# A change to a kernel

A Trainium2 kernel in raw Bass. Each change is traced through the code before it is run; then its result is given, and at the end why.

## The inputs

From the reference program:

~~~python
kernel_name = 'mk_gnn_ffn_d1_gnn_r8_36dc0c'
~~~

The reference program's inputs, by name, type and shape:

~~~text
x: float32 [1250, 1024]
src: int32 [40000]
dst: int32 [40000]
L0_gnn_W_self0: float32 [1024, 1024]
L0_gnn_W_neigh0: float32 [1024, 1024]
L0_gnn_b0: float32 [1024]
L0_gnn_W_self1: float32 [1024, 1024]
L0_gnn_W_neigh1: float32 [1024, 1024]
L0_gnn_b1: float32 [1024]
L0_ffn_W_fc: float32 [4096, 1024]
L0_ffn_W_proj: float32 [1024, 4096]
~~~

## The kernel

This version passes the check below. Parts that the changes do not touch are left out, as marked.

~~~python
from contextlib import ExitStack
import concourse.bass as bass
from concourse import mybir
F32 = mybir.dt.float32
F32R = mybir.dt.float32r
BF16 = mybir.dt.bfloat16
F16 = mybir.dt.float16
I32 = mybir.dt.int32
ALU = mybir.AluOpType
ACT = mybir.ActivationFunctionType
AX = mybir.AxisListType
ds = bass.ds
NODES, D, F, EDGES = 1250, 1024, 4096, 40000
P = 125
CHUNKS = EDGES // P
GROUP = 4
GROUPS = CHUNKS // GROUP
T = 128
TILES = (NODES + T - 1) // T
PADDED = TILES * T
LAST_ROWS = NODES - (TILES - 1) * T
KD = D // 128
HALF = 512
WINDOW = 32
SHIFT = 5
WINDOWS = PADDED // WINDOW
WINDOW_COLS = WINDOW * TILES
PER_TILE = T // WINDOW
FIRST_WINDOW = 7 * PER_TILE
COUNT_TILES = 1
SET = 3
# ... lines 32 to 38 stand in the diff
LN_STEPS = 9
SAFE_GROUPS = 8.0
assert SAFE_GROUPS * GROUP * P <= 4095
# ... lines 42 to 47 left out
GROUPS_OF_TILES = ((0, 6, ((0, 384), (384, 384))), (6, 4, ((0, 3 * T + LAST_ROWS),)))
Y_START = 16
ADDED = (2 * GROUPS_OF_TILES[0][1] * BLOCKS, 2 * GROUPS_OF_TILES[1][1] * (BLOCKS - 1))
LIF_STEPS = 3 * (STEPS - 1) + 2
# ... lines 52 to 74 stand in the diff
            w_fc, w_proj, out):
    with ExitStack() as ctx:
        def sem(name):
            return ctx.enter_context(nc.semaphore(name))
# ... lines 79 to 103 left out
        ident = put("ident", [128, 128], F32)
# ... lines 105 to 133 left out
        counts_tile, edge_col, iota, zero_w, current, src_hot, key_hot, dist = put_from(
# ... lines 135 to 187 left out
        bank = ctx.enter_context(nc.psum_tensor("bank", [128, 8, HALF], F32))
        constants = sem("constants")
        rows_in = sem("rows_in")
        edges_in = sem("edges_in")
        edge_steps = sem("edge_steps")
        edge_cols_ready = sem("edge_cols_ready")
        bounds_turned = sem("bounds_turned")
        range_ready = sem("range_ready")
        min_spread = sem("min_spread")
        held_ready = sem("held_ready")
        held_summed = sem("held_summed")
        many_steps = sem("many_steps")
        many_ready = sem("many_ready")
        table_loaded = sem("table_loaded")
        current_ready = sem("current_ready")
# ... lines 203 to 206 left out
        key_hot_ready = [sem(f"key_hot_ready{s}") for s in range(3)]
        hot_used = [sem(f"hot_used{s}") for s in range(3)]
        counts_summed = sem("counts_summed")
        counts_copied = sem("counts_copied")
        at_stored = sem("at_stored")
# ... lines 212 to 218 stand in the diff
        ln_std = sem("ln_std")
        row_ready = sem("row_ready")
# ... lines 221 to 268 left out
        SPIKE_STAGES = [[(half, 0)] * (half < LAST_HALVES) + [(h, (step + 1) // 2) for h, step in stage if step % 2 == 1]
# ... lines 270 to 272 left out
            return (lif_a, lif_b)[t % 2][:, half % 2 * HALF:(half % 2 + 1) * HALF]
        def half_of(tiles, half):
# ... lines 275 to 283 stand in the diff
            return xt[n % 2][:, h, 4 * q:4 * q + 4, :]
        def turned(l, n):
            return TILES * l + n
        def wait_taken(engine, u):
            if A0 <= u < G0:
                engine.wait_ge(pair_taken, u + 1)
            elif G0 <= u < A1:
                engine.wait_ge(row_ready, turned(1, u - G0) + 1)
            elif A1 <= u < G1:
                engine.wait_ge(pair_taken, u + 1 - TILES)
            else:
                engine.wait_ge(x1_ready, u - G1 + 1)
        def two_banks(u):
            return bank[:, 2 * (u % 2):2 * (u % 2) + 2, :]
        def range_registers(engine, name):
            return [engine.alloc_register(f"{name}_{end}{j}") for j in range(2) for end in ("first", "end")]
        def load_ranges(engine, registers, w):
            engine.load(registers, window_range[0:1, ds(2 * w, 4)])
# ... lines 302 to 307 stand in the diff
            w_dram = [v.rearrange("(k p) n -> k p n", p=128) for v in (w_neigh0, w_self0, w_neigh1, w_self1)]
            EDGE_PARTS = ((0, 112), (112, P))
            def x_rows(n):
                return x[n * T:n * T + rows_of(n), :]
            def load_w(phase, k):
                if phase > 0:
                    if k < 2:
                        sp.wait_ge(w_low, w_lows(phase - 1, k))
                    elif k < KD - 1:
                        sp.wait_ge(w_used, (KD - 1) * (phase - 1) + k + 1)
                    else:
                        sp.wait_ge(pair_done, 2 * ((A0, S0, A1)[phase - 1] + TILES))
                sp.dma_start(raw_w(k), w_dram[phase][k]).then_inc(w_in[k], 16)
            def load_x(n):
                if n >= 2:
                    sp.wait_ge(row_ready, turned(0, n - 2) + 1)
                sp.dma_start(rows[n % 2][0:rows_of(n), :], x_rows(n)).then_inc(x_in[n % 2], 16)
# ... lines 325 to 339 left out
            def store_part(stage, p):
                if stage == S0:
                    wait_taken(sp, S0 + p)
# ... lines 343 to 355 left out
            def load_at(stage, n):
                sp.wait_ge(pair_done, 2 * (stage + n - 1 if n >= 2 or stage == G0 else G0 + TILES))
# ... lines 358 to 374 stand in the diff
                if n == 1:
                    load_w(1, 0)
                    load_w(1, 1)
# ... lines 378 to 380 left out
                if n in A0_STORES:
                    store_counts(A0_STORES.index(n))
            for k in range(2, KD):
                load_w(1, k)
            for p in range(TILES):
                if p + 1 < TILES and p >= 1:
# ... lines 387 to 394 stand in the diff
            sp.wait_ge(at_stored, 16 * TILES)
            for j in range(2):
                sp.dma_start(at_raw[j][:, :, :], at_dram[j]).then_inc(at_in[j], 16)
            store_part(S0, TILES - 1)
# ... lines 399 to 450 left out
            def store_x2(n):
                sp.wait_ge(row_low, 2 * turned(2, n) + 2)
                c = (n - n0 // T) * T
                for h in (HI, LO):
                    sp.dma_start(x2_dram[:, :, h, c:c + T], xt[n % 2][:, h, :, :].bitcast(F32)).then_inc(x2_stored[n % 2], 16)
            sp.wait_ge(w_low, w_lows(3, KD - 1))
            load_fc(0, 0, 0, after_first=False)
            load_fc(1, 1, 1, after_first=False)
            for n in range(TILES):
                if n >= 1:
# ... lines 461 to 465 left out
                    if n - 1 >= n0 // T:
                        store_x2(n - 1)
            sp.wait_ge(pair_done, 2 * (G1 + TILES - 1))
            load_pr(0, 0, 0, after_first=False)
            sp.wait_ge(pair_done, 2 * (G1 + TILES))
            load_pr(1, 1, 1, after_first=False)
# ... lines 472 to 480 stand in the diff
                        load_fc(F_TILES * g + 2 * i + q, q, 2 * i + q)
                        load_pr(F_TILES * g + 2 * i + q, q, 2 * i + q)
# ... lines 483 to 491 left out
        def _(pool):
            nc.gpsimd.memset(ident[:, :], 0.0).then_inc(constants, 1)
            for first, base_value in ((window_first, 0), (window_next, WINDOW)):
                nc.gpsimd.iota(first[:, :, :], pattern=[[WINDOW, WINDOWS], [0, GROUP]], base=base_value,
                               channel_multiplier=0, allow_small_or_imprecise_dtypes=True).then_inc(constants, 1)
            pool.wait_ge(constants, 1)
# ... lines 498 to 504 left out
            nc.gpsimd.iota(iota[:, :], pattern=[[1, WINDOW_COLS]], base=0, channel_multiplier=0,
                           allow_small_or_imprecise_dtypes=True).then_inc(constants, 1)
            nc.gpsimd.memset(zero_w[:, :], 0.0).then_inc(constants, 1)
            nc.gpsimd.memset(edge_col[:, :, CHUNKS:], NO_KEY).then_inc(constants, 1)
            nc.gpsimd.memset(ones_col[:, :], 1.0).then_inc(constants, 1)
            nc.gpsimd.memset(ones_narrow[:, :], 1.0).then_inc(constants, 1)
            nc.gpsimd.memset(ones_square[:, :], 1.0).then_inc(constants, 1)
            pool.wait_ge(constants, 4)
            nc.gpsimd.tensor_copy(ident_narrow[:, :], ident[:, :]).then_inc(constants, 1)
            early_registers = range_registers(pool, "pool_early")
            registers = range_registers(pool, "pool")
            def head_of_block(i, first, end):
                pool.wait_ge(hot_used[HEAD_SET], i + 1)
                nc.gpsimd.tensor_copy(current[:, :, :], edge_col[:, :, ds(first - SET, SET)]).then_inc(current_ready, 1)
                pool.wait_ge(current_ready, i + 1)
                pool.sem_inc(current_seen, 1)
                for c in range(SET):
# ... lines 522 to 531 stand in the diff
            with pool.Fori(FIRST_WINDOW // 2, WINDOWS // 2) as pair:
                ranges = load_ranges(pool, early_registers, 2 * pair)
# ... lines 534 to 556 left out
        def _(act):
# ... lines 558 to 584 left out
            def high_of_w(phase, k):
                act.wait_ge(w_in[k], 16 * (phase + 1))
                if phase > 0 and k < 2:
                    act.wait_ge(w_used, (KD - 1) * (phase - 1) + k + 1)
                nc.scalar.activation(w[:, k, HI, :], raw_w(k), ACT.Copy).then_inc(w_high, 1)
            visit = act.alloc_register("act_visit")
# ... lines 591 to 601 stand in the diff
                        chunk = g + (SET * LOOP_SETS.index(ACT_SET) + c)
                        ins = nc.scalar.activation(dist[:, c, :], iota[0:P, 0:128], ACT.Square,
                                                   bias=edge_col[:, 0, ds(chunk, 1)], scale=-1.0)
                    ins.then_inc(dist_ready, 1)
                    act.wait_ge(dist_ready, visit)
                    act.wait_ge(hot_used[ACT_SET], visit)
# ... lines 608 to 614 stand in the diff
                act.wait_ge(counts_summed, i + 1)
                c = i % PER_TILE * WINDOW
                nc.scalar.activation(counts_tile[:, t % COUNT_TILES, :, c:c + WINDOW],
                                     bank[:, 4 + i % 2, 0:WINDOW_COLS].rearrange("p (a m) -> p a m", a=TILES),
                                     ACT.Copy).then_inc(counts_copied, 1)
            act.wait_ge(constants, 7)
# ... lines 621 to 627 left out
            standard_deviation(0, 1)
            high_of_w(0, 6)
# ... lines 630 to 653 stand in the diff
            for k in range(4, KD):
# ... lines 655 to 663 stand in the diff
                if n >= 1:
                    high_of_row(1, n - 1, ACT.Relu)
                if 2 <= n < KD:
# ... lines 667 to 700 left out
            def ffn_block(g, b, first=False, last=False):
                _, count, columns = GROUPS_OF_TILES[g]
# ... lines 703 to 744 left out
        def _(dve):
            def extent_of_chunks():
                dve.wait_ge(rows_in, 16)
                nc.vector.tensor_copy(dst_rows_f[:, :, :], dst_int[:, :, :]).then_inc(edge_steps, 1)
                dve.wait_ge(edge_steps, 1)
                nc.vector.tensor_reduce(chunk_min[:, :], dst_rows_f[:, :, :], AX.X, ALU.min).then_inc(edge_steps, 1)
                nc.vector.tensor_reduce(chunk_max[:, :], dst_rows_f[:, :, :], AX.X, ALU.max).then_inc(edge_steps, 1)
            def chunks_of_windows():
                dve.wait_ge(edge_steps, 3)
                dve.wait_ge(constants, 6)
                every_window = [GROUPS, WINDOWS, GROUP]
                nc.vector.tensor_tensor(below[:, :, :], window_next[:, :, :],
                                        chunk_min[:, :].unsqueeze(1).to_broadcast(every_window), ALU.is_gt).then_inc(edge_steps, 1)
                nc.vector.tensor_tensor(above[:, :, :], window_first[:, :, :],
                                        chunk_max[:, :].unsqueeze(1).to_broadcast(every_window), ALU.is_le).then_inc(edge_steps, 1)
                nc.vector.tensor_reduce(group_min[:, :], chunk_min[:, :], AX.X, ALU.min).then_inc(edge_steps, 1)
                nc.vector.tensor_reduce(group_max[:, :], chunk_max[:, :], AX.X, ALU.max).then_inc(edge_steps, 1)
                dve.wait_ge(edge_steps, 5)
                nc.vector.tensor_tensor(may_hold[:, :, :], below[:, :, :], above[:, :, :], ALU.mult).then_inc(edge_steps, 1)
                dve.wait_ge(edge_steps, 8)
                nc.vector.tensor_tensor(below[:, :, :], may_hold[:, :, :], from_end[:, :, :], ALU.mult).then_inc(edge_steps, 1)
                nc.vector.tensor_tensor(above[:, :, :], may_hold[:, :, :], from_start[:, :, :], ALU.mult).then_inc(edge_steps, 1)
                dve.wait_ge(edge_steps, 10)
                nc.vector.tensor_reduce(bounds[:, 0, :], below[:, :, :], AX.X, ALU.max).then_inc(edge_steps, 1)
                nc.vector.tensor_reduce(bounds[:, 1, :], above[:, :, :], AX.X, ALU.max).then_inc(edge_steps, 1)
                nc.vector.tensor_scalar(min_diag[:, :], ident[0:GROUPS, 0:GROUPS], group_min[:, 0:1], None,
                                        ALU.mult).then_inc(many_steps, 1)
            def bounds_of_windows():
                dve.wait_ge(bounds_turned, 2)
                nc.vector.tensor_reduce(bound_col[:, :], bank[0:WINDOWS, 5, 0:2 * GROUPS].rearrange("w (e g) -> w e g", e=2),
                                        AX.X, ALU.max).then_inc(edge_steps, 1)
            def keys_and_ranges():
                dve.wait_ge(edges_in, 64)
                nc.vector.tensor_scalar(tmp_int[:, 0, :], edge_int[:, 0, :], 7, None, ALU.logical_shift_right).then_inc(edge_steps, 1)
                nc.vector.tensor_scalar(tmp_int[:, 1, :], edge_int[:, 0, :], 127, None, ALU.bitwise_and).then_inc(edge_steps, 1)
                nc.vector.tensor_scalar(tmp_int[:, 2, :], edge_int[:, 1, :], SHIFT, None,
                                        ALU.logical_shift_right).then_inc(edge_steps, 1)
                dve.wait_ge(edge_steps, 16)
                dve.wait_ge(constants, 10)
                nc.vector.tensor_copy(edge_col[:, 0, 0:CHUNKS], tmp_int[:, 1, :]).then_inc(edge_cols_ready, 1)
# ... lines 785 to 790 stand in the diff
                dve.wait_ge(edge_steps, 18)
                nc.vector.tensor_scalar(range_f[:, 0, :], range_f[:, 0, :], float(CHUNKS + SET - 1), None,
                                        ALU.min).then_inc(edge_steps, 1)
                nc.vector.scalar_tensor_tensor(out=edge_col[:, 1, 0:CHUNKS], in0=tmp_int[:, 2, :],
                                               scalar=float(WINDOW_COLS - WINDOW), in1=key_part[:, :],
                                               op0=ALU.mult, op1=ALU.add).then_inc(edge_cols_ready, 1)
                dve.wait_ge(edge_steps, 19)
                nc.vector.scalar_tensor_tensor(out=range_f[:, 1, :], in0=range_f[:, 0, :], scalar=1.0,
                                               in1=ends[:, 1, :], op0=ALU.add, op1=ALU.max).then_inc(edge_steps, 1)
                dve.wait_ge(edge_steps, 20)
                nc.vector.tensor_copy(window_range[:, :].rearrange("p (t e) -> p e t", e=2),
                                      range_f[:, :, :]).then_inc(range_ready, 1)
            def groups_of_targets():
                dve.wait_ge(min_spread, 1)
                every_min = bank[0:GROUPS, 5, SPREAD_AT:SPREAD_AT + GROUPS]
                nc.vector.tensor_scalar(held_from[:, :], every_min, group_min[:, 0:1], None, ALU.is_ge).then_inc(many_steps, 1)
                dve.wait_ge(many_steps, 2)
                nc.vector.scalar_tensor_tensor(out=held[:, :], in0=every_min, scalar=group_max[:, 0:1],
                                               in1=held_from[:, :], op0=ALU.is_le, op1=ALU.mult).then_inc(held_ready, 1)
            def most_groups():
                dve.wait_ge(held_summed, 1)
                nc.vector.tensor_reduce(many[:, 0:1], bank[0:1, 5, SPREAD_AT:SPREAD_AT + GROUPS], AX.X,
                                        ALU.max).then_inc(many_steps, 1)
                dve.wait_ge(many_steps, 3)
                nc.vector.tensor_scalar(many_int[:, 0:1], many[:, 0:1], SAFE_GROUPS, None, ALU.is_gt).then_inc(many_ready, 1)
                nc.vector.tensor_scalar(many_int[:, 1:2], many[:, 0:1], SAFE_GROUPS, None, ALU.is_le).then_inc(many_ready, 1)
# ... lines 817 to 828 stand in the diff
                        for c in range(SET):
                            chunk = g + (SET * place + c)
                            if s != ACT_SET:
                                nc.vector.tensor_scalar(src_hot[:, s, c, :], iota[0:P, 0:128],
                                                        edge_col[:, 0, ds(chunk, 1)], None, ALU.is_equal)
                            ins = nc.vector.tensor_scalar(key_hot[:, s, c, :], iota[0:P, :], float(v * WINDOW_COLS),
# ... lines 835 to 845 stand in the diff
                    nc.vector.bn_stats(stats[:, j, q, :], source[:, q * HALF:(q + 1) * HALF]).then_inc(ln_steps, 1)
                dve.wait_ge(ln_steps, LN_STEPS * i + 2)
# ... lines 848 to 851 left out
                nc.vector.tensor_scalar(newton[:, j:j + 1], mean_var[:, j, 1:2], EPS, None, ALU.add).then_inc(ln_steps, 1)
# ... lines 853 to 856 left out
                nc.vector.tensor_scalar(newton[:, j:j + 1], newton[:, j:j + 1], -0.5, 1.5, ALU.mult, ALU.add).then_inc(ln_steps, 1)
# ... lines 858 to 860 left out
                nc.vector.tensor_scalar(target[:, :], source[:, :], mean_var[:, j, 0:1], rstd[:, j:j + 1],
                                        ALU.subtract, ALU.mult).then_inc(row_ready, 1)
# ... lines 863 to 877 left out
            def low_of_z(stage, p):
                n, u = ORDER[stage][p], stage + p
                dve.wait_ge(z_high, 2 * ((TILES if stage == A1 else 0) + p) + 2)
                nc.vector.tensor_tensor(z[:, n, LO, :].rearrange("p (q c) -> p q c", q=2), two_banks(u),
                                        z[:, n, HI, :].bitcast(F32).rearrange("p (q c) -> p q c", q=2),
                                        ALU.subtract).then_inc(pair_taken, 1)
            def low_of_w(phase, k):
# ... lines 885 to 921 stand in the diff
            for k in range(4, KD):
                low_of_w(1, k)
            def take_self(stage, p):
# ... lines 925 to 927 left out
                if p == 0:
                    dve.wait_ge(bias_in, 16 * (1 if stage == S0 else 2))
# ... lines 930 to 933 left out
                if stage == S1:
                    wait_taken(dve, u)
                    dve.wait_ge(res_in[j], 16 * (p // 2 + 1))
                    nc.vector.tensor_tensor(rows[j][:, :], rows[j][:, :], rows[2 + j][:, :], ALU.add).then_inc(part_ready, 1)
# ... lines 938 to 943 left out
            def inverse_degree(n):
                dve.wait_ge(deg_done, n + 1)
                nc.vector.tensor_scalar(dinv[:, n:n + 1], bank[:, 4, n:n + 1], 1.0, None, ALU.max).then_inc(deg_steps, 1)
                dve.wait_ge(deg_steps, 2 * n + 1)
                nc.vector.reciprocal(dinv[:, n:n + 1], dinv[:, n:n + 1]).then_inc(deg_steps, 1)
            def take_aggregate(l, n):
# ... lines 950 to 956 left out
                ins = nc.vector.scalar_tensor_tensor(out=target, in0=two_banks(u), scalar=dinv[:, n:n + 1], in1=part,
                                                     op0=ALU.mult, op1=ALU.add)
                ins.then_inc((row_ready, x1_ready)[l], 1)
                if l == 1:
# ... lines 961 to 973 stand in the diff
                if n >= 1:
                    take_aggregate(0, n - 1)
                    sum_at(n)
                if n < 2:
                    low_of_w(2, n)
# ... lines 979 to 1043 left out
            def hidden_part(g, b, first=False, last=False, spiking=False):
                _, count, columns = GROUPS_OF_TILES[g]
# ... lines 1046 to 1058 left out
            def add_share(g, b, n, halves=(0, 1)):
                _, count, _ = GROUPS_OF_TILES[g]
# ... lines 1061 to 1106 left out
            def result(half):
# ... lines 1108 to 1110 left out
                nc.vector.scalar_tensor_tensor(out=part, in0=bank[:, 4 + half % 4, :],
                                               scalar=1.0 / STEPS, in1=part,
                                               op0=ALU.mult, op1=ALU.add).then_inc(result_ready, 1)
# ... lines 1114 to 1123 left out
        def _(pe):
            for s in range(3):
                pe.sem_inc(hot_used[s], 1)
            visit = pe.alloc_register("pe_visit")
            pe.reg_mov(visit, 1)
# ... lines 1129 to 1135 stand in the diff
                if s == ACT_SET:
                    pe.wait_ge(act_hot_ready, next_visit)
                pe.wait_ge(key_hot_ready[s], use)
                for c in range(SET):
# ... lines 1140 to 1159 stand in the diff
                for q in range(2):
                    if t >= 1:
                        pe.wait_ge(row_low, 2 * (t - 1) + q + 1)
                    for k in range(4):
                        c = (4 * q + k) * 128
                        ins = nc.tensor.transpose(bank[:, 6 + q, k * T:(k + 1) * T], rows[2 + n % 2][:, c:c + 128],
                                                  ident[:, :])
                    ins.then_inc(row_turned, 1)
            def dense(stage, p, between=None):
                u, phase, n = stage + p, PHASE[stage], ORDER[stage][p]
                j = p % 2
                if stage == A0:
                    pe.wait_ge(row_low, 2 * turned(0, n) + 2)
                elif p < 2:
                    if stage == A1:
                        pe.wait_ge(row_low, 2 * turned(1, n) + 2)
                else:
                    pe.wait_ge(xt_in[j], 16 * ((phase - 1) * (TILES // 2 - 1) + p // 2))
                if u >= 2:
                    wait_taken(pe, u - 2)
                for k in range(KD):
# ... lines 1181 to 1190 stand in the diff
                                                   w[:, k, b, q * HALF:(q + 1) * HALF],
                                                   start=(k == 0 and m == 0), stop=(k == KD - 1 and m == 2))
                            if k == KD - 1 and m == 2:
                                ins.then_inc(pair_done, 1)
                    if k < KD - 1 and p == TILES - 1:
                        ins.then_inc(w_used, 1)
            def turn_bounds():
                pe.wait_ge(edge_steps, 12)
                for e in range(2):
                    nc.tensor.transpose(bank[0:WINDOWS, 5, e * GROUPS:(e + 1) * GROUPS], bounds[:, e, :],
                                        ident[0:GROUPS, 0:GROUPS]).then_inc(bounds_turned, 1)
            def spread_bounds():
                pe.wait_ge(edge_steps, 13)
                for e in range(2):
                    c = BOUND_ROW + e * WINDOWS
                    nc.tensor.matmul(bank[0:1, 5, c:c + WINDOWS], bound_col[:, e:e + 1], ident[0:WINDOWS, 0:WINDOWS],
                                     start=True, stop=True).then_inc(bounds_turned, 1)
                pe.wait_ge(many_steps, 1)
                pe.wait_ge(constants, 14)
                nc.tensor.matmul(bank[0:GROUPS, 5, SPREAD_AT:SPREAD_AT + GROUPS], ones_square[:, :], min_diag[:, :],
                                 start=True, stop=True).then_inc(min_spread, 1)
            def sum_held():
# ... lines 1213 to 1234 stand in the diff
            def aggregate(l, n):
                u, j = (G0, G1)[l] + n, n % 2
                def products(left, s, exact):
                    for b in (HI, LO):
# ... lines 1239 to 1272 left out
            def ffn_block(g, b, first=False, last=False):
                _, count, columns = GROUPS_OF_TILES[g]
# ... lines 1275 to 1365 left out
~~~

## The check

Each version is built for the chip and then run in the instruction-level simulator with its race detector on. The run must end, and the outputs must be finite and agree with the reference within bounds. A version can fail by a data race, a semaphore race, a deadlock, NaN or inf, wrong values, a read of memory that it has not written, or a refusal by the build. The simulator fills memory that was never written with NaN and refuses most reads of bytes that still belong to an earlier tile.

## Change 1, to the kernel above

~~~diff
--- before.py
+++ after.py
@@ -32,7 +32,7 @@
 HEAD_SET, LOOP_SETS = 0, (1, 2)
 ACT_SET = 2
 LOOP_CHUNKS = SET * len(LOOP_SETS)
-PAD_CHUNKS = 8
+PAD_CHUNKS = 56
 NO_KEY = -1.0e6
 HI, LO = 0, 1
 EPS = 1e-5
@@ -52,23 +52,28 @@
 SPIKE_SLOTS = 13
 MEM_STEPS = 2 * (STEPS - 1)
 BOUND_ROW, SPREAD_AT = 2 * GROUPS, 2 * GROUPS + 2 * WINDOWS
-A0_STORES = (5, 9)
+A0_STORES = (5, 7, 9)
 PASSES = ((HI, HI), (HI, LO), (LO, HI))
 A0, S0, G0, A1, S1, G1 = (TILES * stage for stage in range(6))
 ORDER = {A0: list(range(TILES)), S0: [8, 9] + list(range(8)), A1: [8, 9] + list(range(8)),
          S1: [6, 7, 8, 9] + list(range(6))}
 PHASE = {A0: 0, S0: 1, A1: 2, S1: 3}
-BLOCK_SLOTS = {}
-for _unit, _ks in [(A0 + 1, (6,))] + [(A0 + n, (3,)) for n in range(2, TILES)] + [(S0 + p, (0, 2, 4, 6)) for p in range(1, 8)] + [(S0 + 8, (0, 2, 4))]:
-    for _k in _ks:
-        BLOCK_SLOTS.setdefault(_unit, []).append((_k, sum(map(len, BLOCK_SLOTS.values()))))
-assert sum(map(len, BLOCK_SLOTS.values())) == WINDOWS
+EXTRA_TURNS = {0: 8, 1: 3, 2: 2, 3: 1, 4: 1, 5: 1, 6: 1, 7: 1, 8: 1}
 def window_of(i):
     return (i + FIRST_WINDOW) % WINDOWS
 def tile_of(i):
     return window_of(i) // PER_TILE
-def blocks_of(unit):
-    return [i for _, i in BLOCK_SLOTS.get(unit, [])]
+def extra_turns(i):
+    return EXTRA_TURNS.get(window_of(i), 0)
+TURNS = [(i, j) for i in range(WINDOWS) for j in range(extra_turns(i) + 1)]
+STEP_SLOTS, _count = {}, 0
+for _unit, _ks in ([(A0 + 3, (5,))] + [(A0 + n, (3, 6)) for n in range(4, TILES - 1)] + [(A0 + 9, (2,)), (S0, (5, 6, 7))]
+                   + [(S0 + p, (0, 1, 2, 4, 5, 6)) for p in range(1, 5)] + [(S0 + p, (0, 2, 3, 5, 6)) for p in range(5, 9)]):
+    STEP_SLOTS[_unit] = list(zip(_ks, TURNS[_count:]))
+    _count += len(STEP_SLOTS[_unit])
+assert _count == len(TURNS)
+def steps_of(unit):
+    return [step for _, step in STEP_SLOTS.get(unit, [])]
 def rows_of(n):
     return LAST_ROWS if n == TILES - 1 else T
 def gnn_ffn(nc, x, dst_cols, src_cols, dst_rows, w_self0, w_neigh0, b0, w_self1, w_neigh1, b1,
@@ -212,7 +217,6 @@
         w_in = [sem(f"w_in{k}") for k in range(KD)]
         w_high = sem("w_high")
         w_low = sem("w_low")
-        w_low_pool = sem("w_low_pool")
         w_used = sem("w_used")
         x_in = [sem(f"x_in{j}") for j in range(2)]
         ln_steps = sem("ln_steps")
@@ -275,9 +279,8 @@
             return tiles[:, half // 2, half % 2 * HALF:(half % 2 + 1) * HALF]
         def raw_w(k):
             return w_raw[:, k, :] if k < 2 else w_landing[:, k, LO, :]
-        POOL_LOW = (5, 6)
         def w_lows(phase, k):
-            return KD * phase + k + 1 - (len(POOL_LOW) if phase or k > POOL_LOW[0] else 0)
+            return KD * phase + k + 1
         def row_target(l, n, h, q):
             if l == 2 and n < n0 // T:
                 return x2t0[:, 4 * q:4 * q + 4, h, n * T:(n + 1) * T]
@@ -302,6 +305,18 @@
             values = [bass.RuntimeValue.of_register_unchecked(register, min_val=SET + end, max_val=CHUNKS + 2 + end)
                       for register, end in zip(registers, (0, 1, 0, 1))]
             return values[0:2], values[2:4]
+        def turns_of_step(engine, registers, stop, i, j):
+            if i % 2 == 0 and j == 0:
+                load_ranges(engine, registers, window_of(i))
+            first, end = registers[2 * (i % 2):2 * (i % 2) + 2]
+            if j > 0:
+                engine.reg_add(first, first, LOOP_CHUNKS)
+            if j < extra_turns(i):
+                engine.reg_add(stop, first, 1)
+                end = stop
+            latest = CHUNKS + 2 + LOOP_CHUNKS * j
+            return (bass.RuntimeValue.of_register_unchecked(first, min_val=SET, max_val=latest),
+                    bass.RuntimeValue.of_register_unchecked(end, min_val=SET + 1, max_val=latest + 1))
         block = ctx.enter_context(nc.Block())
         @block.sync
         def _(sp):
@@ -358,17 +373,16 @@
                 sp.dma_start(at_raw[n % 2][:, :, :], at_dram[n]).then_inc(at_in[n % 2], 16)
             def load_bias(vector):
                 sp.dma_start(bias[:, :], vector.partition_broadcast(T)).then_inc(bias_in, 16)
+            load_x(0)
+            for k in range(3):
+                load_w(0, k)
+            load_x(1)
+            for k in range(3, KD):
+                load_w(0, k)
             sp.dma_start(dst_int[:, :, :], dst_rows.rearrange("g (h e) -> g h e", h=GROUP)).then_inc(rows_in, 16)
-            load_x(0)
-            load_w(0, 0)
             for i, columns in enumerate((src_cols, dst_cols)):
                 for a, b in EDGE_PARTS:
                     sp.dma_start(edge_int[a:b, i, :], columns[a:b, :]).then_inc(edges_in, 16)
-            for k in range(1, 4):
-                load_w(0, k)
-            load_x(1)
-            for k in range(4, KD):
-                load_w(0, k)
             for n in range(TILES):
                 if n + 2 < TILES:
                     load_x(n + 2)
@@ -387,8 +401,8 @@
                     load_xt(S0, p + 1)
                 if p >= 1:
                     store_part(S0, p - 1)
-                for i in blocks_of(S0 + p):
-                    if i % PER_TILE == PER_TILE - 1 and i // PER_TILE >= len(A0_STORES):
+                for i, j in steps_of(S0 + p):
+                    if i % PER_TILE == PER_TILE - 1 and j == extra_turns(i) and i // PER_TILE >= len(A0_STORES):
                         store_counts(i // PER_TILE)
             load_w(2, 0)
             load_w(2, 1)
@@ -472,9 +486,9 @@
             store_x1(TILES - 1)
             load_fc(2, 0, 2)
             load_pr(2, 0, 2)
-            store_x2(TILES - 1)
             load_fc(3, 1, 3)
             load_pr(3, 1, 3)
+            store_x2(TILES - 1)
             for g in range(2):
                 with sp.Fori(2 - 2 * g, F_TILES // 2) as i:
                     for q in range(2):
@@ -522,10 +536,6 @@
                     ins = nc.gpsimd.tensor_scalar(src_hot[:, HEAD_SET, c, :], iota[0:P, 0:128], current[:, 0, c:c + 1],
                                                   None, ALU.is_equal)
                 ins.then_inc(src_hot_ready, 1)
-            for k in POOL_LOW:
-                pool.wait_ge(w_high, k + 1)
-                nc.gpsimd.tensor_tensor(w[:, k, LO, :], raw_w(k), w[:, k, HI, :].bitcast(F32),
-                                        ALU.subtract).then_inc(w_low_pool, 1)
             pool.wait_ge(edge_cols_ready, 2)
             pool.wait_ge(range_ready, 1)
             pool.wait_ge(constants, 14)
@@ -591,11 +601,9 @@
             act.reg_mov(visit, 1)
             act.sem_inc(act_hot_ready, 1)
             registers = range_registers(act, "act")
-            ranges = [None]
-            def src_one_hots(i):
-                if i % 2 == 0:
-                    ranges[0] = load_ranges(act, registers, window_of(i))
-                first, end = ranges[0][i % 2]
+            stop = act.alloc_register("act_stop")
+            def src_one_hots(i, j):
+                first, end = turns_of_step(act, registers, stop, i, j)
                 with act.Fori(first, end, LOOP_CHUNKS) as g:
                     act.wait_ge(act_hot_ready, visit)
                     for c in range(SET):
@@ -608,7 +616,9 @@
                     nc.scalar.activation(src_hot[:, ACT_SET, :, :], dist[:, :, :], ACT.Relu, bias=1.0,
                                          scale=-1.0).then_inc(act_hot_ready, 1)
                     act.reg_add(visit, visit, 1)
-            def copy_counts(i):
+            def copy_counts(i, j):
+                if j < extra_turns(i):
+                    return
                 t = i // PER_TILE
                 if i % PER_TILE == 0 and t >= COUNT_TILES:
                     act.wait_ge(at_stored, 16 * (t - COUNT_TILES + 1))
@@ -630,24 +640,27 @@
             high_of_w(0, 7)
             high_of_row(0, 1, ACT.Copy)
             standard_deviation(0, 2)
-            act.wait_ge(edge_cols_ready, 2)
-            act.wait_ge(constants, 14)
-            act.wait_ge(range_ready, 1)
-            act.wait_ge(many_ready, 2)
-            src_one_hots(0)
             for n in range(1, TILES):
-                blocks = blocks_of(A0 + n)
+                steps = steps_of(A0 + n)
                 high_of_z(A0, n - 1)
                 if n + 1 < TILES:
                     high_of_row(0, n + 1, ACT.Copy)
-                copy_counts(blocks[0])
-                for i in blocks[1:]:
-                    src_one_hots(i)
-                    copy_counts(i)
+                for step in steps[0:1]:
+                    copy_counts(*step)
+                for step in steps[1:]:
+                    src_one_hots(*step)
+                    copy_counts(*step)
                 if n + 2 < TILES:
                     standard_deviation(0, n + 2)
+                if n == 2:
+                    act.wait_ge(edge_cols_ready, 2)
+                    act.wait_ge(constants, 14)
+                    act.wait_ge(range_ready, 1)
+                if n == 3:
+                    act.wait_ge(many_ready, 2)
                 if n + 1 < TILES:
-                    src_one_hots(blocks[-1] + 1)
+                    for step in steps_of(A0 + n + 1)[0:1]:
+                        src_one_hots(*step)
             for k in range(4):
                 high_of_w(1, k)
             high_of_z(A0, TILES - 1)
@@ -655,9 +668,9 @@
                 high_of_w(1, k)
             act.sem_inc(hid_relu, 2)
             for p in range(TILES):
-                for i in blocks_of(S0 + p):
-                    src_one_hots(i)
-                    copy_counts(i)
+                for step in steps_of(S0 + p):
+                    src_one_hots(*step)
+                    copy_counts(*step)
             for n in range(TILES):
                 if n < 2:
                     high_of_w(2, n)
@@ -785,6 +798,7 @@
                 nc.vector.scalar_tensor_tensor(out=key_part[:, :], in0=tmp_int[:, 0, :], scalar=float(WINDOW),
                                                in1=edge_int[:, 1, :], op0=ALU.mult, op1=ALU.add).then_inc(edge_steps, 1)
                 dve.wait_ge(bounds_turned, 4)
+                dve.wait_ge(min_spread, 1)
                 ends = bank[0:1, 5, BOUND_ROW:BOUND_ROW + 2 * WINDOWS].rearrange("p (e w) -> p e w", e=2)
                 nc.vector.tensor_scalar(range_f[:, 0, :], ends[:, 0, :], -1.0, float(CHUNKS + SET),
                                         ALU.mult, ALU.add).then_inc(edge_steps, 1)
@@ -817,12 +831,16 @@
             visit = dve.alloc_register("dve_visit")
             dve.reg_mov(visit, 1)
             registers = range_registers(dve, "dve")
-            def key_one_hots(i, v, first, end):
-                dve.wait_ge(current_ready, i + 1)
-                for c in range(SET):
-                    ins = nc.vector.tensor_scalar(key_hot[:, HEAD_SET, c, :], iota[0:P, :], float(v * WINDOW_COLS),
-                                                  current[:, 1, c:c + 1], ALU.add, ALU.is_equal)
-                ins.then_inc(key_hot_ready[HEAD_SET], 1)
+            stop = dve.alloc_register("dve_stop")
+            def key_one_hots(i, j):
+                v = window_of(i)
+                first, end = turns_of_step(dve, registers, stop, i, j)
+                if j == 0:
+                    dve.wait_ge(current_ready, i + 1)
+                    for c in range(SET):
+                        ins = nc.vector.tensor_scalar(key_hot[:, HEAD_SET, c, :], iota[0:P, :], float(v * WINDOW_COLS),
+                                                      current[:, 1, c:c + 1], ALU.add, ALU.is_equal)
+                    ins.then_inc(key_hot_ready[HEAD_SET], 1)
                 with dve.Fori(first, end, LOOP_CHUNKS) as g:
                     for place, s in enumerate(LOOP_SETS):
                         dve.wait_ge(hot_used[s], visit)
@@ -835,11 +853,6 @@
                                                           edge_col[:, 1, ds(chunk, 1)], ALU.add, ALU.is_equal)
                         ins.then_inc(key_hot_ready[s], 1)
                     dve.reg_add(visit, visit, 1)
-            ranges = [None]
-            def block_of_edges(i):
-                if i % 2 == 0:
-                    ranges[0] = load_ranges(dve, registers, window_of(i))
-                key_one_hots(i, window_of(i), *ranges[0][i % 2])
             def layer_norm(l, n, source, target):
                 i, j = turned(l, n), n % 2
                 for q in range(2):
@@ -885,37 +898,40 @@
                 dve.wait_ge(w_high, KD * phase + k + 1)
                 nc.vector.tensor_tensor(w[:, k, LO, :], raw_w(k), w[:, k, HI, :].bitcast(F32),
                                         ALU.subtract).then_inc(w_low, 1)
-            extent_of_chunks()
             norm_x(0)
-            chunks_of_windows()
             low_of_row(0, 0)
-            for k in range(2):
-                low_of_w(0, k)
-            bounds_of_windows()
-            for k in range(2, POOL_LOW[0]):
+            for k in range(4):
                 low_of_w(0, k)
             norm_x(1)
-            low_of_w(0, KD - 1)
+            for k in range(4, KD):
+                low_of_w(0, k)
             low_of_row(0, 1)
-            keys_and_ranges()
-            groups_of_targets()
             norm_x(2)
-            most_groups()
-            dve.wait_ge(range_ready, 1)
-            dve.wait_ge(edge_cols_ready, 2)
-            dve.wait_ge(constants, 14)
-            block_of_edges(0)
             for n in range(1, TILES):
-                blocks = blocks_of(A0 + n)
                 low_of_z(A0, n - 1)
+                if n == 2:
+                    bounds_of_windows()
                 if n + 1 < TILES:
                     low_of_row(0, n + 1)
-                for i in blocks[1:]:
-                    block_of_edges(i)
+                if n == 1:
+                    extent_of_chunks()
+                    chunks_of_windows()
+                elif n == 2:
+                    keys_and_ranges()
+                    groups_of_targets()
+                elif n == 3:
+                    most_groups()
+                for step in steps_of(A0 + n)[1:]:
+                    key_one_hots(*step)
                 if n + 2 < TILES:
                     norm_x(n + 2)
+                if n == 2:
+                    dve.wait_ge(range_ready, 1)
+                    dve.wait_ge(edge_cols_ready, 2)
+                    dve.wait_ge(constants, 14)
                 if n + 1 < TILES:
-                    block_of_edges(blocks[-1] + 1)
+                    for step in steps_of(A0 + n + 1)[0:1]:
+                        key_one_hots(*step)
             for k in range(4):
                 low_of_w(1, k)
             low_of_z(A0, TILES - 1)
@@ -961,13 +977,13 @@
                     dve.wait_ge(x1_ready, n + 1)
                     layer_norm(1, n, rows[j], rows[2 + j])
             for p in range(TILES):
-                blocks = blocks_of(S0 + p)
+                steps = steps_of(S0 + p)
                 if p >= 1:
                     take_self(S0, p - 1)
-                for i in blocks[1 if p else 0:]:
-                    block_of_edges(i)
-                for i in blocks_of(S0 + p + 1)[0:1]:
-                    block_of_edges(i)
+                for step in steps[1 if p else 0:]:
+                    key_one_hots(*step)
+                for step in steps_of(S0 + p + 1)[0:1]:
+                    key_one_hots(*step)
             sum_at(0)
             take_self(S0, TILES - 1)
             for n in range(TILES):
@@ -1129,7 +1145,7 @@
             next_visit = pe.alloc_register("pe_next_visit")
             pe.reg_mov(next_visit, 2)
             registers = range_registers(pe, "pe")
-            ranges = [None]
+            stop = pe.alloc_register("pe_stop")
             def products_of_set(i, s, use, start=False):
                 if s == HEAD_SET:
                     pe.wait_ge(src_hot_ready, use)
@@ -1140,20 +1156,20 @@
                     ins = nc.tensor.matmul(bank[:, 4 + i % 2, 0:WINDOW_COLS], src_hot[:, s, c, :], key_hot[:, s, c, :],
                                            start=(start and c == 0), stop=False)
                 ins.then_inc(hot_used[s], 1)
-            def block_of_edges(i):
-                if i % 2 == 0:
-                    ranges[0] = load_ranges(pe, registers, window_of(i))
-                first, end = ranges[0][i % 2]
-                if i >= 2:
-                    pe.wait_ge(counts_copied, i - 1)
-                products_of_set(i, HEAD_SET, i + 1, start=True)
+            def step_of_edges(i, j):
+                first, end = turns_of_step(pe, registers, stop, i, j)
+                if j == 0:
+                    if i >= 2:
+                        pe.wait_ge(counts_copied, i - 1)
+                    products_of_set(i, HEAD_SET, i + 1, start=True)
                 with pe.Fori(first, end, LOOP_CHUNKS) as g:
                     for s in LOOP_SETS:
                         products_of_set(i, s, visit)
                     pe.reg_add(visit, visit, 1)
                     pe.reg_add(next_visit, next_visit, 1)
-                nc.tensor.matmul(bank[:, 4 + i % 2, 0:2], zero_w[:, :], iota[0:P, 0:2], start=False,
-                                 stop=True).then_inc(counts_summed, 1)
+                if j == extra_turns(i):
+                    nc.tensor.matmul(bank[:, 4 + i % 2, 0:2], zero_w[:, :], iota[0:P, 0:2], start=False,
+                                     stop=True).then_inc(counts_summed, 1)
             def turn_row(l, n):
                 t = turned(l, n)
                 pe.wait_ge(row_ready, t + 1)
@@ -1181,10 +1197,7 @@
                     if between is not None and k in between:
                         between[k]()
                     if p == 0:
-                        if phase == 0 and k in POOL_LOW:
-                            pe.wait_ge(w_low_pool, k - POOL_LOW[0] + 1)
-                        else:
-                            pe.wait_ge(w_low, w_lows(phase, k))
+                        pe.wait_ge(w_low, w_lows(phase, k))
                     for m, (a, b) in enumerate(PASSES):
                         for q in range(2):
                             ins = nc.tensor.matmul(bank[:, 2 * (u % 2) + q, :], xt[j][:, a, k, :],
@@ -1213,22 +1226,43 @@
                 pe.wait_ge(held_ready, 1)
                 nc.tensor.matmul(bank[0:1, 5, SPREAD_AT:SPREAD_AT + GROUPS], ones_narrow[:, :], held[:, :],
                                  start=True, stop=True).then_inc(held_summed, 1)
+            def turn_bounds():
+                pe.wait_ge(edge_steps, 12)
+                for e in range(2):
+                    nc.tensor.transpose(bank[0:WINDOWS, 5, e * GROUPS:(e + 1) * GROUPS], bounds[:, e, :],
+                                        ident[0:GROUPS, 0:GROUPS]).then_inc(bounds_turned, 1)
+            def spread_bounds():
+                pe.wait_ge(edge_steps, 13)
+                for e in range(2):
+                    c = BOUND_ROW + e * WINDOWS
+                    nc.tensor.matmul(bank[0:1, 5, c:c + WINDOWS], bound_col[:, e:e + 1], ident[0:WINDOWS, 0:WINDOWS],
+                                     start=True, stop=True).then_inc(bounds_turned, 1)
+                pe.wait_ge(many_steps, 1)
+                pe.wait_ge(constants, 14)
+                nc.tensor.matmul(bank[0:GROUPS, 5, SPREAD_AT:SPREAD_AT + GROUPS], ones_square[:, :], min_diag[:, :],
+                                 start=True, stop=True).then_inc(min_spread, 1)
+            def sum_held():
+                pe.wait_ge(held_ready, 1)
+                nc.tensor.matmul(bank[0:1, 5, SPREAD_AT:SPREAD_AT + GROUPS], ones_narrow[:, :], held[:, :],
+                                 start=True, stop=True).then_inc(held_summed, 1)
             pe.wait_ge(constants, 4)
             turn_row(0, 0)
-            dense(A0, 0, {1: turn_bounds, 3: spread_bounds, 6: lambda: turn_row(0, 1)})
+            dense(A0, 0, {4: lambda: turn_row(0, 1)})
             for n in range(1, TILES):
-                between = {k: (lambda i=i: block_of_edges(i)) for k, i in BLOCK_SLOTS.get(A0 + n, [])}
+                between = {k: (lambda step=step: step_of_edges(*step)) for k, step in STEP_SLOTS.get(A0 + n, [])}
                 if n + 1 < TILES:
-                    between[4 if n == 1 else 1] = lambda: turn_row(0, n + 1)
-                if n == 1:
-                    between[3] = sum_held
+                    between[1 if n > 2 else 2] = lambda: turn_row(0, n + 1)
                 if n == 2:
+                    between[0], between[5] = turn_bounds, spread_bounds
+                if n == 3:
+                    between[0] = sum_held
+                if n == 4:
                     pe.wait_ge(many_ready, 2)
                     many_edges = pe.value_load(many_int[0:1, 0:1], min_val=0, max_val=1)
                     few_edges = pe.value_load(many_int[0:1, 1:2], min_val=0, max_val=1)
                 dense(A0, n, between)
             for p in range(TILES):
-                dense(S0, p, {k: (lambda i=i: block_of_edges(i)) for k, i in BLOCK_SLOTS.get(S0 + p, [])})
+                dense(S0, p, {k: (lambda step=step: step_of_edges(*step)) for k, step in STEP_SLOTS.get(S0 + p, [])})
             def degree(n):
                 pe.wait_ge(at_sum_ready, n + 1)
                 nc.tensor.matmul(bank[:, 4, n:n + 1], at_sum[:, :], ones_col[:, :], start=True, stop=True).then_inc(deg_done, 1)
~~~

### Trace

1. Hunks in order.
- `PAD_CHUNKS` 8 to 56 (width of `edge_col`); `A0_STORES` (5,7,9); `BLOCK_SLOTS` replaced by `EXTRA_TURNS`, `TURNS` and `STEP_SLOTS`.
- `w_low_pool` and `POOL_LOW` removed; `w_lows` becomes `KD*phase+k+1`.
- New `turns_of_step`, with a `stop` register on ACT, DVE and PE.
- SP: x and w loads precede the edge loads; count stores keyed on steps; `store_x2(TILES-1)` two loads later.
- Pool: low parts of w 5 and 6 removed. ACT and DVE: steps, and the edge preparation moved to A0+1..A0+3.
- `keys_and_ranges` gains `wait_ge(min_spread, 1)`.
- PE: steps, w_low wait, helpers defined twice, `between` keys, `many_ready` wait moved to n == 4.

2. Do the slots add up? WINDOWS = 1280/32 = 40. The extras are 8+3+2+6 = 19, so 59 turns. Slots: A0+3 1, A0+4..8 10, A0+9 1, S0 3, S0+1..4 24, S0+5..8 20, which is 59. The assertion holds. The first 12 turns are i = 0..11, windows 28..39, without extras. S0 then has (12,0..2); S0+1 (12,3..8); S0+2 (13,0..3),(14,0..1); S0+3 ends at (17,0); S0+4 at (20,0); S0+5 at 24; S0+8 holds 35..39.

3. Are chunks repeated, lost or out of bounds? Turn j covers 6 chunks at `first`; `reg_add(first, first, LOOP_CHUNKS)` advances it; every turn but the last has `end = first+1`, hence one trip. The last turn runs to the true end. For window 0, j = 8, the greatest `first` is 322+48 = 370, and the last chunk is 375, below 320+56 = 376. Padding holds NO_KEY by `memset(edge_col[:, :, CHUNKS:], NO_KEY)`. A forced trip past the range meets only other windows' keys and adds zeros. ACT there gives Relu(1 − about 1e12) = 0. The growth is 2·48·4 = 384 bytes per partition; the total cannot be formed.

4. Do the four registers survive? `load_ranges` runs at even i with j = 0; odd i uses registers 2:4, untouched by even turns. Each engine walks steps in the same order: ACT and DVE take the first step of the next unit early, and the rest from `[1:]`. `stop` is written only between loops. Values are built afresh after every `reg_add`, so nothing built before a rewrite is used afterwards.

5. Is window_range ready for each load? ACT waits `range_ready` at n == 2 ahead of its first step, and so does DVE. PE's first step is at A0+3, k = 5, behind `sum_held` at k = 0, which waits `held_ready`. That DVE instruction follows the window_range copy on DVE, a strict FIFO queue, and the increment comes at its completion. Covered.

6. Does the preparation deadlock in its new place? DVE n = 1: low_of_z(0), low_of_row(0,2), extent, chunks (edge_steps 12), norm_x(3). PE dense 2 needs row_low 6, given. Its k = 0 turn_bounds needs 12, given; k = 2 turn_row(0,3) needs row_ready 4, given. DVE n = 2: low_of_z(1), bounds (bounds_turned 2 from k = 0) raises edge_steps to 13; PE k = 5 spread_bounds proceeds. low_of_row(0,3) needs ACT's high row after PE k = 2. keys needs bounds_turned 4 and min_spread, both from k = 5. norm_x(4) follows; PE dense 3 k = 1 turns it. No circle. edge_steps still runs 3, 7, 8, 10, 12, 13, 16, 17..20 in the old order.

7. Start of phase 0: DVE does low_of_w 0..3, then norm_x(1); PE's turn_row(0,1) sits at k = 4 and needs row_ready 2 and row_low 2. It needs no w_low above 4. Then low_of_w 4..7 serve k = 4..7. ACT's order in lines 621 to 627 is hidden; the printed `standard_deviation(0, 1)` precedes w 6 and 7, which DVE needs only after norm_x(1).

8. w_low counts: DVE now makes eight increments per phase, in k order. Phase 1, k = 0 waits 9. With the Pool's increments gone, both SP's `w_lows(phase - 1, k)` and PE's wait match, and no printed line names `w_low_pool` any more.

9. Bank 5 carries bounds and odd-i counts. DVE reads `ends` only after `min_spread`, so PE's third matmul there is finished. sum_held writes after `held_ready`, which follows the reads in the DVE queue; most_groups reads after `held_summed`. The first odd step is (1,0) in A0+4, k = 3, after `pe.wait_ge(many_ready, 2)` ahead of dense 4. Step (0,0) at A0+3 uses bank 4. The Trainium skill calls two engines on one bank and quadrant a collision; these waits exclude it.

10. `between` collisions: n = 2 has 0, 2, 5; n = 3 has 0, 1, 5; n = 4..8 have 1, 3, 6; n = 9 has 2. None overwritten. The lambda over n runs inside its iteration. The second helper definitions are identical.

11. Count stores. counts_tile has one slot, so copy 4 (ACT n = 5) needs at_stored 16: SP n = 5 stores tile 0 after copy 3, earlier in ACT n = 5. Copy 8 (n = 7) needs 32: SP n = 7. SP's load_x(9) there waits row_ready 8, norm_x(7), which is DVE n = 5. Copy 12 completes in S0+1, needing 48 from SP n = 9, which waits on copy 11 at ACT n = 9.
In S0, i = 15 is stored at SP p = 3; copy (16,1) in the same unit needs it. SP first waits take_self(S0,2), at the head of DVE p = 3, so it proceeds. Copy 36 at S0+8 follows the store of i = 35 at p = 8 alike. PE's (18,0) needs counts_copied 17, met after that store.

12. Lockstep of one-hot sets: DVE at the end of p = 1 builds (13,0) and may stall until PE reaches S0+2, k = 0. PE's dense(S0,2) waits take_self(0), already issued at DVE p = 1. For S0+1, (12,3) is built at p = 0. counts_summed rises only at `j == extra_turns(i)`, and copy_counts returns for other j, so both count blocks.

13. `store_x2(TILES - 1)` now follows load_fc(3) and load_pr(3). Could block 1 need that store? load_fc(2) and load_pr(2) already preceded it; the waits of block 1 lie in hidden lines.

14. Scratch placed by `put_from` (lines 105 to 187) may share bytes with buffers live at A0+1..3; the addresses are hidden, and no printed line shows an overlap.

15. Weighing: counts, bounds, semaphores and bank 5 agree throughout. The riskiest new access is the padded read at chunk 375, closed by `PAD_CHUNKS = 56` and the NO_KEY memset; next is bank 5 at step (1,0), closed by `pe.wait_ge(many_ready, 2)`. What remains is hidden aliasing, a possible race. The version is expected to pass.

Verdict before the run: it passes the check (chance of passing: 82 in 100).

### Result

The version passed the check. It also gave the right result on a Trainium2 chip.

## Why change 1 passed

A near version failed with a data race:

~~~text
PsumBankConflict: PSUM bank conflict (core 0): DVE READ(bank) and the earlier PE WRITE(bank) both use PSUM bank 5, partitions 0-31, and nothing orders them: the earlier instruction is PE instruction #163 and engine DVE is only synchronized with PE instructions through #162.
Prior Instruction I-10056 :  PE Matmult wait:S[constants]>=14 out=[dt.float32@bank_set+2800:[[4096, 80], [1, 80]]] in=[dt.float32@min_diag_103_set:[[80, 80], [1, 80]], dt.float32@ones_square_104_set:[[80, 80], [1, 80]]] start_tensor_calc=True stop_tensor_calc=True tile_size=(128, 128) tile_position=(0, 0)  update:S[min_spread]++1
[cut]
~~~

From that version to this one:

~~~diff
--- before.py
+++ after.py
@@ -799,4 +799,5 @@
                                                in1=edge_int[:, 1, :], op0=ALU.mult, op1=ALU.add).then_inc(edge_steps, 1)
                 dve.wait_ge(bounds_turned, 4)
+                dve.wait_ge(min_spread, 1)
                 ends = bank[0:1, 5, BOUND_ROW:BOUND_ROW + 2 * WINDOWS].rearrange("p (e w) -> p e w", e=2)
                 nc.vector.tensor_scalar(range_f[:, 0, :], ends[:, 0, :], -1.0, float(CHUNKS + SET),
~~~

The easiest place to break was PSUM bank 5 once the edge preparation moved into A0+2. `spread_bounds` on PE issues three matmuls: two raise `bounds_turned` to 4, and the third writes `SPREAD_AT` and raises `min_spread`. DVE's `keys_and_ranges` then reads `ends`, which are other columns of the same bank.

The message states the rule: a DVE read and a PE write on bank 5, partitions 0-31, must be ordered. The PSUM page agrees that disjoint columns in one bank and quadrant still collide.

With only `dve.wait_ge(bounds_turned, 4)`, DVE is synchronized through PE #162, while #163 is still open. #163 carries `update:S[min_spread]++1`, and its offset 2800 is 5·512 + 240, which is `SPREAD_AT`. The message cuts off the DVE instruction, so the first read of `ends`, in the instruction that writes `range_f[:, 0, :]`, is the likely partner. The added `dve.wait_ge(min_spread, 1)` orders #163 before that read and before the later `ends[:, 1, :]` read.

In the earlier kernel `low_of_row(0, 1)` stood before `keys_and_ranges`, and PE turned that row at k = 6, after `spread_bounds` at k = 3. That likely ordered the pair, though its waits are left out. Here `turn_row(0, 3)` sits at k = 2, before `spread_bounds` at k = 5, so no such cover remains.

The trace in hindsight. The forecast was right, and step 9 decided it: `ends` is read only after `min_spread`.

Step 4 is false for S0 in "ACT and DVE take the first step of the next unit early": ACT there runs `for step in steps_of(S0 + p)` in place; DVE alone runs ahead.

Step 12 is false in that building (13,0) "may stall until PE reaches S0+2, k = 0": `extra_turns(13)` is 3, so that turn makes one trip and, of PE, waits only for its earlier visits, the last possible one at S0+1, k = 6. A last turn that is built early and makes several trips can stall that way; the conclusion stands.

Steps 13 and 14 rested on left-out lines, as did part of step 7; the check found no fault there.

To carry over. When PSUM work is moved between slots of an engine's stream, check for each reader that its wait covers every earlier write to the same bank and quadrant, including writes to other columns that raise a different semaphore.
